# A change to a kernel

A Trainium2 kernel in raw Bass. Each change is traced through the code before it is run; then its result is given, and at the end why.

## The inputs

The reference program's inputs, by name, type and shape:

~~~text
L0_attn_x: float32 [2, 4096, 512]
L0_attn_time_maa_x: float32 [512]
L0_attn_time_maa: float32 [4, 1, 1, 512]
L0_attn_maa_w1: float32 [128, 512]
L0_attn_maa_w2: float32 [4, 32, 512]
L0_attn_decay_w1: float32 [64, 512]
L0_attn_decay_w2: float32 [64, 512]
L0_attn_aaa_w1: float32 [16, 512]
L0_attn_aaa_w2: float32 [16, 512]
L0_attn_kkk_w1: float32 [16, 512]
L0_attn_kkk_w2: float32 [16, 512]
L0_attn_gate_w1: float32 [128, 512]
L0_attn_gate_w2: float32 [128, 512]
L0_attn_ma_w1: float32 [16, 512]
L0_attn_ma_w2: float32 [16, 512]
L0_attn_mk_w1: float32 [16, 512]
L0_attn_mk_w2: float32 [16, 512]
L0_attn_time_decay: float32 [512]
L0_attn_time_faaaa: float32 [512]
L0_attn_time_aaaaa: float32 [512]
L0_attn_time_misc_a: float32 [512]
L0_attn_time_misc_k: float32 [512]
L0_attn_Wr: float32 [512, 512]
L0_attn_Wk: float32 [512, 512]
L0_attn_Wv: float32 [512, 512]
L0_attn_Wo: float32 [512, 512]
L0_attn_ln_w: float32 [512]
L0_attn_ln_b: float32 [512]
L0_ffn_weight_q: int8 [512, 512]
L0_ffn_weight_scale: float32 [512]
L0_ffn_bias: float32 [512]
~~~

## The kernel

This version passes the check below. Parts that the changes do not touch are left out, as marked.

~~~python
from contextlib import ExitStack
import concourse.bass as bass
from concourse import mybir
F32 = mybir.dt.float32
BF16 = mybir.dt.bfloat16
I8 = mybir.dt.int8
ALU = mybir.AluOpType
ACT = mybir.ActivationFunctionType
AX = mybir.AxisListType
P = 128
HS = 32
CHUNK = 32
HALF = CHUNK // 2
TB = 64
DECAY_SCALE = -0.6065306597126334
LN_EPS = 1e-5
GN_EPS = 64e-5
KK_FLOOR = 1e-24
SIG_FLOOR = 2.0 ** -60
SS_SCALE = 2.0 ** 20
LN_SS_SCALE = 20 * 0.6931471805599453
Q_EPS = 1e-6
ROUND = 1.5 * 2.0 ** 23
ONE_ROW = 96
def count(i, per_tile, k):
    return i * per_tile + k
def rwkv_ffn_kernel(nc, a, out):
    B, T, C = a["x"].shape
    KB = C // P
    QH = P // HS
    NC = TB // CHUNK
    G = KB * B * NC
    GS = KB * B
    TOK = B * TB
    W = KB * TOK
    NT = T // TB
    assert TOK == P and W == 512 and C % P == 0
    with ExitStack() as ctx:
        def sb(name, shape, dt=F32):
            return ctx.enter_context(nc.sbuf_tensor(name, shape, dt))
        def sem(name):
            return ctx.enter_context(nc.semaphore(name))
# ... lines 43 to 51 left out
        DEC, AAA, MA, KKK, MK = range(5)
# ... lines 53 to 55 left out
        ffn_scale, ffn_bias = sb("ffn_scale", [P, C]), sb("ffn_bias", [P, C])
        ident = sb("ident", [P, P])
        ident_bf = sb("ident_bf", [P, P], BF16)
        ident32 = sb("ident32", [P, HS])
        head_ones = sb("head_ones", [P, P])
        head_avg = sb("head_avg", [P, P])
        head_center = sb("head_center", [P, P])
# ... lines 63 to 67 left out
        chunk_reset = sb("chunk_reset", [P, W], BF16)
        one_row = sb("one_row", [P, 1])
        minus_half = sb("minus_half", [P, 1])
        gn_eps = sb("gn_eps", [P, 1])
        ss_shift = sb("ss_shift", [P, 1])
        xin = sb("xin", [P, C])
        bn1, mv1, rs1 = sb("bn1", [P, 6]), sb("mv1", [P, 2]), sb("rs1", [P, 2])
        xn = sb("xn", [P, C])
        xT = sb("xT", [P, KB, B, TB + 1])
        xx = sb("xx", [P, KB, B, TB])
        mix = sb("mix", [P, KB, B, TB])
# ... lines 79 to 94 left out
        aq = sb("aq", [P, G, 2, CHUNK])
        bt, kt = sb("bt", [P, G, CHUNK]), sb("kt", [P, G, CHUNK])
        vT, bT, kT = (sb(n, [P, G, HS]) for n in ("vT", "bT", "kT"))
        pm = sb("pm", [P, G, 2, CHUNK])
# ... lines 99 to 104 left out
        u_sb = sb("u_sb", [P, GS, HS])
        state = [sb(f"state{n}", [P, GS, HS]) for n in range(2)]
        s_sum = sb("s_sum", [P, GS, HS])
        xres = sb("xres", [P, C])
        y_sb, yc, ysq = sb("y_sb", [P, W]), sb("yc", [P, W]), sb("ysq", [P, W])
        gn_rstd = sb("gn_rstd", [P, W])
        bn2, mv2, rs2 = sb("bn2", [P, 6]), sb("mv2", [P, 2]), sb("rs2", [P, 2])
        x2n = sb("x2n", [P, C])
        qs = sb("qs", [P, 3])
# ... lines 114 to 117 left out
        banks = [ctx.enter_context(nc.psum_tensor(f"bank{n}", [P, 512], F32)) for n in range(8)]
        fb, rb = banks[:4], banks[4:]
        (loaded, x_loaded, res_loaded, stored, zeroed, pool_const, dve_const, const_done) = (
            sem(n) for n in ("loaded", "x_loaded", "res_loaded", "stored", "zeroed", "pool_const",
                             "dve_const", "const_done"))
        (p_xT, p_lo, p_xm, p_hid, p_z, p_a, p_ma, p_mk, p_k, p_kkk, p_ss, p_v, p_r, p_rk, p_g) = (
            sem(f"p_{n}") for n in "xT lo xm hid z a ma mk k kkk ss v r rk g".split())
        (v_st1, v_xn, v_xx, v_mix, v_xm, v_sigc, v_w, v_cum, v_pl, v_kk, v_ss, v_kkn, v_a, v_b, v_k1,
         v_wm, v_k, v_q, v_rkv, v_tr) = (
            sem(f"v_{n}") for n in
            "st1 xn xx mix xm sigc w cum pl kk ss kkn a b k1 wm k q rkv tr".split())
        (a_carry, a_xT, a_lo, a_hid, a_z, a_sig, a_a, a_ma, a_mk, a_k, a_sq, a_lnsig, a_p, a_pinv,
         a_lnss, a_rn, a_ew, a_v, a_g) = (
            sem(f"a_{n}") for n in
            "carry xT lo hid z sig a ma mk k sq lnsig p pinv lnss rn ew v g".split())
        g_rs1, g_xm, g_k2, g_k3, g_k4, g_b0, g_rk = (
            sem(f"g_{n}") for n in "rs1 xm k2 k3 k4 b0 rk".split())
        (p_sb, p_sk, p_p1, p_l2, p_l3, p_t3, p_et, p_t, p_rhs, p_u, p_s, p_y) = (
            sem(f"p_{n}") for n in "sb sk p1 l2 l3 t3 et t rhs u s y".split())
        (v_pm, v_mt, v_km, v_p1T, v_t1, v_p2T, v_t2, v_p3T, v_t3, v_t3T, v_t, v_ssum, v_state) = (
            sem(f"v_{n}") for n in "pm mt km p1T t1 p2T t2 p3T t3 t3T t ssum state".split())
        a_p1, a_p2, a_p3, a_et, a_rhs, a_u = (sem(f"a_{n}") for n in "p1 p2 p3 et rhs u".split())
        g_pt, g_et, g_t0 = (sem(f"g_{n}") for n in "pt et t0".split())
        p_yc, p_var, p_o, p_qT, p_ffn = (sem(f"p_{n}") for n in "yc var o qT ffn".split())
        (v_z1, v_z2, v_yg, v_x2, v_st2, v_x2n, v_qs, v_q1, v_q2, v_ffn) = (
            sem(f"v_{n}") for n in "z1 z2 yg x2 st2 x2n qs q1 q2 ffn".split())
        a_y, a_yc, a_ysq, a_lnv, a_rstd, a_qT = (
            sem(f"a_{n}") for n in "y yc ysq lnv rstd qT".split())
        g_z3, g_rs2, g_x2b, g_out = (sem(f"g_{n}") for n in "z3 rs2 x2b out".split())
        x_tiles = a["x"].rearrange("b (n t) c -> n b t c", t=TB)
        out_tiles = out.rearrange("b (n t) c -> n b t c", t=TB)
# ... lines 149 to 161 left out
        LIN = 64
        assert R1 <= LIN and LIN + 2 * R2 <= ONE_ROW
        RG = a["maa_w2"].shape[1]
# ... lines 165 to 180 left out
        ALL_LOADED = 16 * (len(plain_loads) + len(padded_loads))
        N_ZEROED = 4
        block = ctx.enter_context(nc.Block())
        def groups_of(c):
            return [(kb * B + b, (kb * B + b) * NC + c) for kb in range(KB) for b in range(B)]
        def quad(h):
            return slice(HS * h, HS * h + HS)
        @block.sync
        def _(sp):
            def load_x(i):
                sp.wait_ge(v_xn, count(i, 1, 0))
                for b in range(B):
                    sp.dma_start(xin[b * TB:(b + 1) * TB, :], x_tiles[i, b]).then_inc(x_loaded, 16)
            def load_residual(m):
                sp.wait_ge(g_x2b, count(m, 1, 0))
                sp.wait_ge(v_x2n, count(m, 1, 0))
                for b in range(B):
                    sp.dma_start(xres[b * TB:(b + 1) * TB, :], x_tiles[m, b]).then_inc(res_loaded, 16)
            def store(m):
                sp.wait_ge(g_out, count(m, 1, 1))
                for b in range(B):
                    sp.dma_start(out_tiles[m, b], o_sb[b * TB:(b + 1) * TB, :]).then_inc(stored, 16)
            for b in range(B):
                sp.dma_start(xin[b * TB:(b + 1) * TB, :], x_tiles[0, b]).then_inc(x_loaded, 16)
            for dst, src in plain_loads:
                sp.dma_start(dst, src).then_inc(loaded, 16)
            sp.wait_ge(zeroed, N_ZEROED)
            for dst, src in padded_loads:
                sp.dma_start(dst, src).then_inc(loaded, 16)
            for b in range(B):
                sp.dma_start(xres[b * TB:(b + 1) * TB, :], x_tiles[0, b]).then_inc(res_loaded, 16)
            load_x(1)
            with sp.Fori(2, NT) as i:
                load_x(i)
                store(i - 2)
# ... lines 216 to 218 left out
            store(NT - 1)
            sp.wait_ge(stored, 32 * NT)
        @block.gpsimd
        def _(pool):
            steps = [0]
            def then(ins):
                steps[0] += 1
                ins.then_inc(pool_const, 1)
                pool.wait_ge(pool_const, steps[0])
            pool.memset(w_maa2[:], 0.0).then_inc(zeroed, 1)
            pool.memset(w_hwa[:], 0.0).then_inc(zeroed, 1)
            pool.memset(w_hk[:], 0.0).then_inc(zeroed, 1)
            pool.memset(w2[:], 0.0).then_inc(zeroed, 1)
            for t in (ident, ident_bf, ident32, head_ones, one_row, state[0], xT):
                then(pool.memset(t[:], 0.0))
            for t in (mask_b, mask_k, mask_half_T, mask_cross_T, chunk_reset, pdec):
                then(pool.memset(t[:], 1.0))
            then(pool.memset(minus_half[:], -0.5))
            then(pool.memset(gn_eps[:], GN_EPS))
            then(pool.memset(ss_shift[:], 0.5 * LN_SS_SCALE))
            then(pool.memset(one_row[ONE_ROW:ONE_ROW + 1, :], 1.0))
            then(pool.memset(chunk_reset[:].rearrange("p (g t) -> p g t", t=CHUNK)[:, :, 0:1], 0.0))
            def keep(t, base, per_row, per_col, compare=ALU.is_ge, fill=0.0):
                then(pool.affine_select(out=t, in_=t, compare_op=compare, fill=fill, base=base,
                                        pattern=[[per_col, t.shape[1]]], channel_multiplier=per_row))
            keep(ident[:], 0, 1, -1, ALU.not_equal, 1.0)
            keep(ident_bf[:], 0, 1, -1, ALU.not_equal, 1.0)
            for h in range(QH):
                q = quad(h)
                then(pool.memset(head_ones[q, q], 1.0))
                keep(ident32[q, :], 0, 1, -1, ALU.not_equal, 1.0)
                keep(mask_k[q, 0, :], -1, -1, 1)
                keep(mask_k[q, 1, :], 0, -1, 1)
# ... lines 252 to 257 left out
                then(pool.memset(mask_cross_T[q, HALF:], 0.0))
            pool.memset(xT[:, :, :, 0:1], 0.0).then_inc(const_done, 1)
            def mul(out_, in0, in1):
                return nc.gpsimd.tensor_tensor(out_, in0, in1, ALU.mult)
            def add(out_, in0, in1):
                return nc.gpsimd.tensor_tensor(out_, in0, in1, ALU.add)
            def norm_rstd(i):
                pool.wait_ge(v_st1, count(i, 3, 3))
                nc.gpsimd.tensor_tensor(rs1[:, 1:2], rs1[:, 0:1], minus_half[:], ALU.pow).then_inc(g_rs1, 1)
            def mixed_inputs(i):
                for g in range(4):
                    pool.wait_ge(v_xm, count(i, 4, g + 1))
                    add(xm[g][:], xm[g][:], xT[:, :, :, 1:]).then_inc(g_xm, 1)
            def key_gate(i):
                pool.wait_ge(v_k1, count(i, 1, 1))
                nc.gpsimd.tensor_tensor(kmod[:], gma[:], kmod[:], ALU.subtract).then_inc(g_k2, 1)
                pool.wait_ge(g_k2, count(i, 1, 1))
                pool.wait_ge(a_k, count(i, 1, 1))
                mul(kmod[:], kmod[:], kraw[:]).then_inc(g_k3, 1)
                pool.wait_ge(v_kkn, count(i, 1, 1))
                mul(ga[:], ga[:], kk[:]).then_inc(g_b0, 1)
                pool.wait_ge(g_k3, count(i, 1, 1))
                pool.wait_ge(a_ew, count(i, 1, 1))
                mul(kmod[:], kmod[:], z[:]).then_inc(g_k4, 1)
            def bonus(i):
                pool.wait_ge(v_q, count(i, 1, 1))
                pool.wait_ge(v_k, count(i, 1, 1))
                mul(gmk[:].rearrange("p (g t) -> p g t", t=CHUNK), aq[:, :, 1, :], kt[:]).then_inc(g_rk, 1)
            def score_parts(m):
                pool.wait_ge(v_mt, count(m, 2, 2))
                pool.wait_ge(p_t, count(m, 1, 0))
                mul(pt[:], mt[:], mask_half_T[:].unsqueeze(1).to_broadcast([P, G, CHUNK])).then_inc(g_pt, 1)
                mul(et[:], mt[:], mask_cross_T[:].unsqueeze(1).to_broadcast([P, G, CHUNK])).then_inc(g_et, 1)
                pool.wait_ge(v_pm, count(m, 2, 2))
                pool.wait_ge(p_u, count(m, NC, 0))
                add(pw[:, :, 1, :], pm[:, :, 0, :],
                    ident32[:].unsqueeze(1).to_broadcast([P, G, CHUNK])).then_inc(g_t0, 1)
            def add_bonus(m):
                pool.wait_ge(v_z2, count(m, 1, 1))
                mul_in = yc[:]
                add(mul_in, mul_in, rkv[:]).then_inc(g_z3, 1)
            def norm2_rstd(m):
                pool.wait_ge(v_st2, count(m, 3, 3))
                nc.gpsimd.tensor_tensor(rs2[:, 1:2], rs2[:, 0:1], minus_half[:], ALU.pow).then_inc(g_rs2, 1)
            def finish(m):
                add(x2b[:], xres[:], ffn_bias[:]).then_inc(g_x2b, 1)
                pool.wait_ge(g_x2b, count(m, 1, 1))
                pool.wait_ge(v_ffn, count(m, 1, 1))
                add(o_sb[:], o_sb[:], x2b[:]).then_inc(g_out, 1)
            pool.wait_ge(loaded, ALL_LOADED)
# ... lines 308 to 325 left out
        def _(act):
            def run(out_, in_, func, **kw):
                return nc.scalar.activation(out_, in_, func, **kw)
            def front_transposed(i):
                act.wait_ge(g_xm, count(i, 4, 0))
                act.wait_ge(v_mix, count(i, 1, 0))
                run(xT[:, :, :, 0:1], xT[:, :, :, TB:TB + 1], ACT.Copy).then_inc(a_carry, 1)
                act.wait_ge(a_carry, count(i, 1, 1))
                act.wait_ge(p_xT, count(i, 1, 1))
                run(xT[:, :, :, 1:], fb[0][:].rearrange("p (k b t) -> p k b t", k=KB, b=B),
                    ACT.Copy).then_inc(a_xT, 1)
            def low_rank(i):
                act.wait_ge(p_lo, count(i, 1, 1))
                run(lo[:], fb[1][:, 0:TOK], ACT.Tanh).then_inc(a_lo, 1)
            def hidden(i):
                for n in range(2):
                    act.wait_ge(p_hid, count(i, 3, n + 1))
                    run(hid[n][0:LIN, :], fb[2 + n][0:LIN, 0:TOK], ACT.Tanh)
                    run(hid[n][LIN:, :], fb[2 + n][LIN:, 0:TOK], ACT.Identity,
                        bias=one_row[LIN:, :]).then_inc(a_hid, 1)
                act.wait_ge(p_hid, count(i, 3, 3))
                run(hid[2][:], fb[0][:, 0:TOK], ACT.Tanh).then_inc(a_hid, 1)
# ... lines 348 to 360 left out
            def keys(i):
                act.wait_ge(p_k, count(i, 1, 1))
                run(kraw[:], fb[1][:], ACT.Copy).then_inc(a_k, 1)
                act.wait_ge(v_kk, count(i, 1, 1))
                run(sq[:], kk[:], ACT.Square).then_inc(a_sq, 1)
            def decays(i):
                act.wait_ge(v_sigc, count(i, 1, 1))
                run(lnsig[:], lnsig[:], ACT.Ln).then_inc(a_lnsig, 1)
                act.wait_ge(v_cum, count(i, 1, 1))
                cum_c = cum[:].rearrange("p (g t) -> p g t", t=CHUNK)
                run(pdec[:, :, 1:], cum_c, ACT.Exp, scale=DECAY_SCALE).then_inc(a_p, 1)
                run(pinv[:], cum[:], ACT.Exp, scale=-DECAY_SCALE).then_inc(a_pinv, 1)
            def key_norm(i):
                act.wait_ge(v_ss, count(i, 1, 1))
                run(rn[:], rn[:], ACT.Ln, scale=SS_SCALE).then_inc(a_lnss, 1)
                act.wait_ge(a_lnss, count(i, 1, 1))
                run(rn[:], rn[:], ACT.Exp, scale=-0.5, bias=ss_shift[:]).then_inc(a_rn, 1)
            def values(i):
                act.wait_ge(p_v, count(i, 1, 1))
                act.wait_ge(v_tr, count(i, 3, 0))
                run(val[:], fb[0][:], ACT.Copy).then_inc(a_v, 1)
            def key_decay(i):
                act.wait_ge(v_wm, count(i, 1, 1))
                run(z[:], z[:], ACT.Exp).then_inc(a_ew, 1)
            def output_gate(i):
                act.wait_ge(p_g, count(i, 1, 1))
                act.wait_ge(v_yg, count(i, 1, 0))
                run(gate[:], fb[3][:], ACT.Copy).then_inc(a_g, 1)
            def two_banks(m, psum, done, mine, other):
                for n, bank in ((1, psum[1]), (0, psum[0])):
                    act.wait_ge(done, count(m, 2, 2))
                    if n == 0:
                        act.wait_ge(other, count(m, 2, 1))
                    run(pw[:, 8 * n:8 * n + 8, 0, :],
                        bank[:].rearrange("p (g j t) -> p g j t", j=2, t=CHUNK)[:, :, 0, :],
                        ACT.Copy).then_inc(mine, 1)
            def power1(m):
                act.wait_ge(p_p1, count(m, 1, 1))
                run(pw[:, :, 0, :], rb[0][:].rearrange("p (g t) -> p g t", t=CHUNK), ACT.Copy).then_inc(a_p1, 1)
            def cross(m):
                act.wait_ge(p_et, count(m, 1, 1))
                run(mt[:], rb[2][:].rearrange("p (g t) -> p g t", t=CHUNK), ACT.Copy).then_inc(a_et, 1)
            def chunk_step(m, c):
                act.wait_ge(p_rhs, count(m, NC, c + 1))
                run(rhs_sb[:], rb[0][:, 0:GS * HS].rearrange("p (g t) -> p g t", t=HS), ACT.Copy).then_inc(a_rhs, 1)
                act.wait_ge(p_u, count(m, NC, c + 1))
                run(u_sb[:], rb[1][:, 0:GS * HS].rearrange("p (g t) -> p g t", t=HS), ACT.Copy).then_inc(a_u, 1)
            def head_norm(m):
                act.wait_ge(p_y, count(m, NC, NC))
                run(y_sb[:], rb[3][:], ACT.Copy).then_inc(a_y, 1)
                act.wait_ge(p_yc, count(m, 1, 1))
                act.wait_ge(p_o, count(m, 1, 0))
                run(yc[:], rb[0][:], ACT.Copy).then_inc(a_yc, 1)
                run(ysq[:], rb[0][:], ACT.Square).then_inc(a_ysq, 1)
                act.wait_ge(p_var, count(m, 1, 1))
                run(gn_rstd[:], rb[1][:], ACT.Ln, bias=gn_eps[:]).then_inc(a_lnv, 1)
                act.wait_ge(a_lnv, count(m, 1, 1))
                run(gn_rstd[:], gn_rstd[:], ACT.Exp, scale=-0.5).then_inc(a_rstd, 1)
            def quantised(m):
                act.wait_ge(p_qT, count(m, 1, 1))
                run(qT[:], rb[1][:].bitcast(BF16)[:, 0:W].rearrange("p (k t) -> p k t", k=KB),
                    ACT.Copy).then_inc(a_qT, 1)
            act.wait_ge(loaded, ALL_LOADED)
            act.wait_ge(const_done, 2)
            front_transposed(0)
            low_rank(0)
# ... lines 427 to 434 left out
            with act.Fori(1, NT) as i:
# ... lines 436 to 446 left out
                values(i)
                for c in range(NC):
                    chunk_step(i - 1, c)
                key_decay(i)
# ... lines 451 to 456 left out
            cross(NT - 1)
            for c in range(NC):
                chunk_step(NT - 1, c)
            head_norm(NT - 1)
            quantised(NT - 1)
        @block.vector
        def _(dve):
            V = nc.vector
            def tt(out_, in0, in1, op):
                return V.tensor_tensor(out_, in0, in1, op)
            def by_chunk(t):
                return t[:].rearrange("p (g t) -> p g t", t=CHUNK)
            def norm_input(i):
                dve.wait_ge(x_loaded, count(i, 32, 32))
                V.bn_stats(bn1[:], xin[:]).then_inc(v_st1, 1)
                dve.wait_ge(v_st1, count(i, 3, 1))
                V.bn_aggr(mv1[:], bn1[:]).then_inc(v_st1, 1)
                dve.wait_ge(v_st1, count(i, 3, 2))
                V.tensor_scalar(rs1[:, 0:1], mv1[:, 1:2], LN_EPS, None, ALU.add).then_inc(v_st1, 1)
                dve.wait_ge(g_rs1, count(i, 1, 1))
                dve.wait_ge(p_xT, count(i, 1, 0))
                V.tensor_scalar(xn[:], xin[:], mv1[:, 0:1], rs1[:, 1:2], ALU.subtract,
                                ALU.mult).then_inc(v_xn, 1)
            def shift_mix(i):
                dve.wait_ge(a_xT, count(i, 1, 1))
                tt(xx[:], xT[:, :, :, 0:TB], xT[:, :, :, 1:], ALU.subtract).then_inc(v_xx, 1)
                dve.wait_ge(v_xx, count(i, 1, 1))
                dve.wait_ge(p_lo, count(i, 1, 0))
                for k in range(KB):
                    ins = V.scalar_tensor_tensor(mix[:, k], xx[:, k], maa_x[:, k:k + 1], xT[:, k, :, 1:],
                                                 ALU.mult, ALU.add)
                ins.then_inc(v_mix, 1)
            def mixed_inputs(i):
                readers = (p_hid, count(i, 3, 0)), (p_k, count(i, 1, 0)), (p_v, count(i, 1, 0)), \
                    (p_r, count(i, 1, 0))
                for n, g in enumerate((1, 2, 3, 0)):
                    dve.wait_ge(p_xm, count(i, 4, n + 1))
                    dve.wait_ge(*readers[n])
                    bank = fb[(2 + n) % 4]
                    for k in range(KB):
                        ins = V.scalar_tensor_tensor(
                            xm[n][:, k], bank[:, k * TOK:(k + 1) * TOK].rearrange("p (b t) -> p b t", b=B),
                            maa[:, g, k:k + 1], xx[:, k], ALU.add, ALU.mult)
                    ins.then_inc(v_xm, 1)
            def removal_keys(i):
                dve.wait_ge(p_kkk, count(i, 1, 1))
                dve.wait_ge(a_k, count(i, 1, 1))
                tt(kk[:], fb[2][:], kraw[:], ALU.add).then_inc(v_kk, 1)
            def decays(i):
                dve.wait_ge(a_sig, count(i, 1, 1))
                V.tensor_scalar(lnsig[:], sig[:], SIG_FLOOR, None, ALU.max).then_inc(v_sigc, 1)
                V.tensor_tensor_scan(cum[:], chunk_reset[:], sig[:], 0.0, ALU.mult, ALU.add).then_inc(v_cum, 1)
                dve.wait_ge(a_lnsig, count(i, 1, 1))
                tt(z[:], z[:], lnsig[:], ALU.min).then_inc(v_w, 1)
                dve.wait_ge(v_w, count(i, 1, 1))
                dve.wait_ge(a_mk, count(i, 1, 1))
                V.scalar_tensor_tensor(z[:], z[:], -0.5, gmk[:], ALU.add, ALU.mult).then_inc(v_wm, 1)
            def key_norm(i):
                dve.wait_ge(p_ss, count(i, 1, 1))
                V.tensor_scalar(rn[:], fb[3][:], KK_FLOOR, None, ALU.max).then_inc(v_ss, 1)
                dve.wait_ge(a_ma, count(i, 1, 1))
                V.scalar_tensor_tensor(kmod[:], gma[:], -1.0, ga[:], ALU.add, ALU.mult).then_inc(v_k1, 1)
                dve.wait_ge(a_rn, count(i, 1, 1))
                tt(kk[:], kk[:], rn[:], ALU.mult).then_inc(v_kkn, 1)
            def removal_scaled(i):
                dve.wait_ge(g_b0, count(i, 1, 1))
                dve.wait_ge(a_pinv, count(i, 1, 1))
                dve.wait_ge(p_sb, count(i, 2, 0))
                V.scalar_tensor_tensor(bt[:], by_chunk(ga), -1.0, by_chunk(pinv), ALU.mult,
                                       ALU.mult).then_inc(v_b, 1)
                dve.wait_ge(g_k4, count(i, 1, 1))
                dve.wait_ge(p_sk, count(i, 2, 0))
                tt(kt[:], by_chunk(kmod), by_chunk(pinv), ALU.mult).then_inc(v_k, 1)
            def queries(i):
                dve.wait_ge(p_y, count(i, NC, 0))
                tt(aq[:, :, 0, :], by_chunk(kk), pdec[:, :, 0:CHUNK], ALU.mult).then_inc(v_a, 1)
                V.tensor_copy(plast[:].unsqueeze(2), pdec[:, :, CHUNK:]).then_inc(v_pl, 1)
                dve.wait_ge(p_r, count(i, 1, 1))
                tt(aq[:, :, 1, :], fb[1][:].rearrange("p (g t) -> p g t", t=CHUNK), pdec[:, :, 1:],
                   ALU.mult).then_inc(v_q, 1)
                dve.wait_ge(a_v, count(i, 1, 1))
                V.transpose(vT[:], by_chunk(val)).then_inc(v_tr, 1)
                dve.wait_ge(v_b, count(i, 1, 1))
                V.transpose(bT[:], bt[:]).then_inc(v_tr, 1)
                dve.wait_ge(v_k, count(i, 1, 1))
                V.transpose(kT[:], kt[:]).then_inc(v_tr, 1)
                dve.wait_ge(p_rk, count(i, 1, 1))
                dve.wait_ge(g_z3, count(i, 1, 0))
                tt(rkv[:], fb[2][:], val[:], ALU.mult).then_inc(v_rkv, 1)
            def scores_b(m):
                dve.wait_ge(a_et, count(m, 1, 0))
                dve.wait_ge(p_t, count(m, 1, 0))
                for n in range(2):
                    dve.wait_ge(p_sb, count(m, 2, n + 1))
                    s = rb[n][:].rearrange("p (g j t) -> p g j t", j=2, t=CHUNK)
                    g = slice(8 * n, 8 * n + 8)
                    V.transpose(mt[:, g, :], s[:, :, 0, :]).then_inc(v_mt, 1)
                    tt(pm[:, g, :, :].rearrange("p g j t -> p g (j t)"), rb[n][:].rearrange("p (g j) -> p g j", j=2 * CHUNK),
                       mask_b[:].rearrange("p j t -> p (j t)").unsqueeze(1).to_broadcast([P, 8, 2 * CHUNK]),
                       ALU.mult).then_inc(v_pm, 1)
            def scores_k(m):
                for n in range(2):
                    dve.wait_ge(p_sk, count(m, 2, n + 1))
                    g = slice(8 * n, 8 * n + 8)
                    tt(km[:, g, :, :].rearrange("p g j t -> p g (j t)"),
                       rb[2 + n][:].rearrange("p (g j) -> p g j", j=2 * CHUNK),
                       mask_k[:].rearrange("p j t -> p (j t)").unsqueeze(1).to_broadcast([P, 8, 2 * CHUNK]),
                       ALU.mult).then_inc(v_km, 1)
            def power1(m):
                dve.wait_ge(a_p1, count(m, 1, 1))
                V.transpose(pt[:], pw[:, :, 0, :]).then_inc(v_p1T, 1)
            def two_banks(m, psum, done, mine, other):
                for n in range(2):
                    dve.wait_ge(done, count(m, 2, 2))
                    if n == 1:
                        dve.wait_ge(other, count(m, 2, 1))
                    g = slice(8 * n, 8 * n + 8)
                    tt(pw[:, g, 1, :], psum[n][:].rearrange("p (g j t) -> p g j t", j=2, t=CHUNK)[:, :, 1, :],
                       pw[:, g, 1, :], ALU.add).then_inc(mine, 1)
            def transpose_power(m, ready, done):
                dve.wait_ge(ready, count(m, 2, 2))
                V.transpose(pt[:], pw[:, :, 0, :]).then_inc(done, 1)
            def half_inverse(m):
                dve.wait_ge(p_t3, count(m, 1, 1))
                tt(pw[:, :, 1, :], rb[1][:].rearrange("p (g t) -> p g t", t=CHUNK), pw[:, :, 1, :],
                   ALU.add).then_inc(v_t3, 1)
                dve.wait_ge(v_t3, count(m, 1, 1))
                V.transpose(pt[:], pw[:, :, 1, :]).then_inc(v_t3T, 1)
            def inverse(m):
                dve.wait_ge(p_t, count(m, 1, 1))
                tt(pw[:, :, 1, :], rb[3][:].rearrange("p (g t) -> p g t", t=CHUNK), pw[:, :, 1, :],
                   ALU.add).then_inc(v_t, 1)
            def chunk_step(m, c):
                dve.wait_ge(p_s, count(m, NC, c + 1))
                tt(s_sum[:], rb[2][:, 0:GS * HS].rearrange("p (g t) -> p g t", t=HS), state[c % 2][:],
                   ALU.add).then_inc(v_ssum, 1)
                dve.wait_ge(v_ssum, count(m, NC, c + 1))
                pl = plast[:].rearrange("p (g c) -> p g c", c=NC)[:, :, c:c + 1].to_broadcast([P, GS, HS])
                tt(state[(c + 1) % 2][:], s_sum[:], pl, ALU.mult).then_inc(v_state, 1)
            def head_norm(m):
                dve.wait_ge(a_rstd, count(m, 1, 1))
                dve.wait_ge(a_yc, count(m, 1, 1))
                tt(yc[:], yc[:], gn_rstd[:], ALU.mult).then_inc(v_z1, 1)
                dve.wait_ge(v_z1, count(m, 1, 1))
                for k in range(KB):
                    c = slice(k * TOK, (k + 1) * TOK)
                    ins = V.tensor_scalar(yc[:, c], yc[:, c], ln_w[:, k:k + 1], ln_b[:, k:k + 1], ALU.mult,
                                          ALU.add)
                ins.then_inc(v_z2, 1)
            def gate_heads(m):
                dve.wait_ge(g_z3, count(m, 1, 1))
                dve.wait_ge(a_g, count(m, 1, 1))
                tt(yc[:], yc[:], gate[:], ALU.mult).then_inc(v_yg, 1)
            def residual(m):
                dve.wait_ge(p_o, count(m, 1, 1))
                dve.wait_ge(res_loaded, count(m, 32, 32))
                tt(xres[:], rb[0][:], xres[:], ALU.add).then_inc(v_x2, 1)
                dve.wait_ge(v_x2, count(m, 1, 1))
                V.bn_stats(bn2[:], xres[:]).then_inc(v_st2, 1)
                dve.wait_ge(v_st2, count(m, 3, 1))
                V.bn_aggr(mv2[:], bn2[:]).then_inc(v_st2, 1)
                dve.wait_ge(v_st2, count(m, 3, 2))
                V.tensor_scalar(rs2[:, 0:1], mv2[:, 1:2], LN_EPS, None, ALU.add).then_inc(v_st2, 1)
            def quantise(m):
                dve.wait_ge(g_rs2, count(m, 1, 1))
                V.tensor_scalar(x2n[:], xres[:], mv2[:, 0:1], rs2[:, 1:2], ALU.subtract, ALU.mult).then_inc(v_x2n, 1)
                dve.wait_ge(v_x2n, count(m, 1, 1))
                V.tensor_reduce(qs[:, 0:1], x2n[:], AX.X, ALU.max, apply_absolute_value=True).then_inc(v_qs, 1)
                dve.wait_ge(v_qs, count(m, 3, 1))
                V.tensor_scalar(qs[:, 1:2], qs[:, 0:1], Q_EPS, 1.0 / 127.0, ALU.max, ALU.mult).then_inc(v_qs, 1)
                dve.wait_ge(v_qs, count(m, 3, 2))
                V.reciprocal(qs[:, 2:3], qs[:, 1:2]).then_inc(v_qs, 1)
                dve.wait_ge(v_qs, count(m, 3, 3))
                V.tensor_scalar(x2n[:], x2n[:], qs[:, 2:3], ROUND, ALU.mult, ALU.add).then_inc(v_q1, 1)
                dve.wait_ge(v_q1, count(m, 1, 1))
                V.tensor_scalar(q_bf[:], x2n[:], ROUND, 127.0, ALU.subtract, ALU.min).then_inc(v_q2, 1)
            def feed_forward(m):
                dve.wait_ge(p_ffn, count(m, 1, 1))
                dve.wait_ge(stored, count(m, 32, 0))
                V.scalar_tensor_tensor(o_sb[:], rb[2][:], qs[:, 1:2], ffn_scale[:], ALU.mult,
                                       ALU.mult).then_inc(v_ffn, 1)
            dve.wait_ge(loaded, ALL_LOADED)
            dve.wait_ge(const_done, 1)
            V.tensor_copy(w_ffn[:], w_ffn_i8[:])
            for k in range(KB):
                V.tensor_scalar(head_f[:, k, :], head_ones[:], faaaa[:, k:k + 1], None, ALU.mult)
            V.tensor_scalar(head_avg[:], head_ones[:], 1.0 / HS, None, ALU.mult).then_inc(dve_const, 1)
            dve.wait_ge(dve_const, 1)
            tt(head_center[:], ident[:], head_avg[:], ALU.subtract).then_inc(const_done, 1)
            norm_input(0)
            shift_mix(0)
# ... lines 648 to 653 left out
            with dve.Fori(1, NT) as i:
# ... lines 655 to 668 left out
                inverse(i - 1)
                for c in range(NC):
                    chunk_step(i - 1, c)
                removal_scaled(i)
# ... lines 673 to 686 left out
            inverse(NT - 1)
            for c in range(NC):
                chunk_step(NT - 1, c)
            head_norm(NT - 1)
# ... lines 691 to 695 left out
        def _(pe):
            mm = nc.tensor.matmul
            def full(bank, weights, x, n=TOK):
                for ob in range(weights.shape[2] // P):
                    for k in range(KB):
                        ins = mm(bank[:, ob * n:(ob + 1) * n], weights[:, k, ob * P:(ob + 1) * P],
                                 x[:, k].rearrange("p b t -> p (b t)"), start=(k == 0), stop=(k == KB - 1))
                return ins
            def second(bank, weights, hidden):
                for ob in range(KB):
                    ins = mm(bank[:, ob * TOK:(ob + 1) * TOK], weights[:, ob * P:(ob + 1) * P], hidden[:],
                             start=True, stop=True)
                return ins
            def systems(groups):
                return [(n, g, quad(h)) for n, g in groups for h in range(QH)]
            def fixed_wait():
                pe.wait_ge(const_done, 2)
            all_groups = [(g, g) for g in range(G)]
            def transposed_input(i):
                pe.wait_ge(v_xn, count(i, 1, 1))
                pe.wait_ge(a_v, count(i, 1, 0))
                for k in range(KB):
                    ins = nc.tensor.transpose(fb[0][:, k * TOK:(k + 1) * TOK], xn[:, k * P:(k + 1) * P], ident[:])
                ins.then_inc(p_xT, 1)
            def low_rank(i):
                pe.wait_ge(v_mix, count(i, 1, 1))
                pe.wait_ge(v_q, count(i, 1, 0))
                full(fb[1], w_maa1, mix).then_inc(p_lo, 1)
            def mixed_inputs(i):
                pe.wait_ge(a_lo, count(i, 1, 1))
                pe.wait_ge(v_rkv, count(i, 1, 0))
                pe.wait_ge(a_g, count(i, 1, 0))
                for n, g in enumerate((1, 2, 3, 0)):
                    second(fb[(2 + n) % 4], w_maa2[:, g, :], lo).then_inc(p_xm, 1)
            def hidden(i):
                for n, (x, w) in enumerate(((xm[0], w_hwa), (xm[1], w_hk), (xm[3], w_gate1))):
                    pe.wait_ge(g_xm, count(i, 4, (1, 2, 4)[n]))
                    full(fb[(2 + n) % 4], w, x).then_inc(p_hid, 1)
            def gates(i):
                pe.wait_ge(a_hid, count(i, 3, 1))
                second(fb[1], w2[:, DEC, :], hid[0]).then_inc(p_z, 1)
                second(fb[2], w2[:, AAA, :], hid[0]).then_inc(p_a, 1)
                pe.wait_ge(a_hid, count(i, 3, 2))
                second(fb[3], w2[:, MA, :], hid[0]).then_inc(p_ma, 1)
                pe.wait_ge(a_hid, count(i, 3, 3))
                second(fb[0], w2[:, MK, :], hid[1]).then_inc(p_mk, 1)
            def keys(i):
                pe.wait_ge(a_sig, count(i, 1, 1))
                full(fb[1], w_k, xm[1]).then_inc(p_k, 1)
                pe.wait_ge(a_a, count(i, 1, 1))
                second(fb[2], w2[:, KKK, :], hid[1]).then_inc(p_kkk, 1)
            def key_norm(i):
                pe.wait_ge(a_sq, count(i, 1, 1))
                pe.wait_ge(a_ma, count(i, 1, 1))
                mm(fb[3][:], head_ones[:], sq[:], start=True, stop=True).then_inc(p_ss, 1)
            def values(i):
                pe.wait_ge(a_mk, count(i, 1, 1))
                full(fb[0], w_v, xm[2]).then_inc(p_v, 1)
            def queries(i):
                pe.wait_ge(a_k, count(i, 1, 1))
                full(fb[1], w_r, xm[3]).then_inc(p_r, 1)
            def output_gate(i):
                pe.wait_ge(v_ss, count(i, 1, 1))
                second(fb[3], w_gate2, hid[2]).then_inc(p_g, 1)
            def bonus(i):
                pe.wait_ge(g_rk, count(i, 1, 1))
                pe.wait_ge(v_kk, count(i, 1, 1))
                for k in range(KB):
                    c = slice(k * TOK, (k + 1) * TOK)
                    ins = mm(fb[2][:, c], head_f[:, k, :], gmk[:, c], start=True, stop=True)
                ins.then_inc(p_rk, 1)
            def scores(m, keys_, ready, psum, freed, done):
                pe.wait_ge(*ready)
                for sem_, value in freed:
                    pe.wait_ge(sem_, value)
                fixed_wait()
                for n, g, q in systems(all_groups):
                    ins = mm(psum[n // 8][q, 64 * (n % 8):64 * (n % 8) + 64], keys_[q, g, :],
                             aq[q, g].rearrange("p j t -> p (j t)"), start=True, stop=True)
                    if n % 8 == 7 and q.start == P - HS:
                        ins.then_inc(done, 1)
            def scores_b(m):
                pe.wait_ge(v_b, count(m, 1, 1))
                pe.wait_ge(v_x2, count(m, 1, 0))
                scores(m, bt, (v_q, count(m, 1, 1)), rb[0:2], [(a_qT, count(m, 1, 0))], p_sb)
            def scores_k(m):
                pe.wait_ge(v_k, count(m, 1, 1))
                scores(m, kt, (v_ffn, count(m, 1, 0)), rb[2:4], [(a_y, count(m, 1, 0))], p_sk)
            def power1(m):
                pe.wait_ge(g_pt, count(m, 1, 1))
                pe.wait_ge(v_pm, count(m, 2, 1))
                pe.wait_ge(v_pm, count(m, 2, 2))
                fixed_wait()
                for n, g, q in systems(all_groups):
                    ins = mm(rb[0][q, HS * n:HS * n + HS], pt[q, g, :], pm[q, g, 0, :], start=True, stop=True)
                ins.then_inc(p_p1, 1)
            def square_and_apply(m, ready, psum, freed, done):
                for sem_, value in (*ready, *freed):
                    pe.wait_ge(sem_, value)
                fixed_wait()
                for n, g, q in systems(all_groups):
                    ins = mm(psum[n // 8][q, 64 * (n % 8):64 * (n % 8) + 64], pt[q, g, :],
                             pw[q, g].rearrange("p j t -> p (j t)"), start=True, stop=True)
                ins.then_inc(done, 2)
            def power2(m):
                square_and_apply(m, [(v_p1T, count(m, 1, 1)), (g_t0, count(m, 1, 1))], rb[1:3],
                                 [(v_km, count(m, 2, 1))], p_l2)
            def power3(m):
                square_and_apply(m, [(v_p2T, count(m, 1, 1)), (v_t1, count(m, 2, 2))], (rb[3], rb[0]),
                                 [(v_km, count(m, 2, 2)), (a_p1, count(m, 1, 1))], p_l3)
            def product(bank, left, right):
                for n, g, q in systems(all_groups):
                    ins = mm(bank[q, HS * n:HS * n + HS], left[q, g, :], right(q, g), start=True, stop=True)
                return ins
            def half_inverse(m):
                pe.wait_ge(v_p3T, count(m, 1, 1))
                pe.wait_ge(v_t2, count(m, 2, 2))
                fixed_wait()
                product(rb[1], pt, lambda q, g: pw[q, g, 1, :]).then_inc(p_t3, 1)
            def cross(m):
                pe.wait_ge(g_et, count(m, 1, 1))
                pe.wait_ge(v_t3, count(m, 1, 1))
                fixed_wait()
                product(rb[2], et, lambda q, g: pw[q, g, 1, :]).then_inc(p_et, 1)
            def inverse(m):
                pe.wait_ge(a_et, count(m, 1, 1))
                pe.wait_ge(v_t3T, count(m, 1, 1))
                pe.wait_ge(a_p3, count(m, 2, 2))
                fixed_wait()
                product(rb[3], pt, lambda q, g: mt[q, g, :]).then_inc(p_t, 1)
            def chunk_step(m, c, between):
                old = state[c % 2]
                pe.wait_ge(v_tr, count(m, 3, 3))
                pe.wait_ge(v_state, count(m, NC, c))
                fixed_wait()
                for n, g, q in systems(groups_of(c)):
                    o = rb[0][q, HS * n:HS * n + HS]
                    mm(o, km[q, g, 0, :], vT[q, g, :], start=True, stop=False)
                    ins = mm(o, aq[q, g, 0, :], old[q, n, :], start=False, stop=True)
                ins.then_inc(p_rhs, 1)
                between[0]()
                pe.wait_ge(v_t, count(m, 1, 1))
                pe.wait_ge(a_rhs, count(m, NC, c + 1))
                fixed_wait()
                for n, g, q in systems(groups_of(c)):
                    ins = mm(rb[1][q, HS * n:HS * n + HS], pw[q, g, 1, :], rhs_sb[q, n, :], start=True, stop=True)
                ins.then_inc(p_u, 1)
                between[1]()
                pe.wait_ge(a_u, count(m, NC, c + 1))
                fixed_wait()
                for n, g, q in systems(groups_of(c)):
                    o = rb[2][q, HS * n:HS * n + HS]
                    mm(o, bT[q, g, :], u_sb[q, n, :], start=True, stop=False)
                    ins = mm(o, kT[q, g, :], vT[q, g, :], start=False, stop=True)
                ins.then_inc(p_s, 1)
                for n, g, q in systems(groups_of(c)):
                    o = rb[3][q, g * CHUNK:(g + 1) * CHUNK]
                    mm(o, old[q, n, :], aq[q, g, 1, :], start=True, stop=False)
                    mm(o, u_sb[q, n, :], pm[q, g, 1, :], start=False, stop=False)
                    ins = mm(o, vT[q, g, :], km[q, g, 1, :], start=False, stop=True)
                ins.then_inc(p_y, 1)
            def head_norm(m):
                pe.wait_ge(a_y, count(m, 1, 1))
                mm(rb[0][:], head_center[:], y_sb[:], start=True, stop=True).then_inc(p_yc, 1)
                pe.wait_ge(a_ysq, count(m, 1, 1))
                mm(rb[1][:], head_avg[:], ysq[:], start=True, stop=True).then_inc(p_var, 1)
            def project_out(m):
                pe.wait_ge(v_yg, count(m, 1, 1))
                for k in range(KB):
                    ins = mm(rb[0][:], yc[:, k * TOK:(k + 1) * TOK], w_o[:, k, :], start=(k == 0), stop=(k == KB - 1))
                ins.then_inc(p_o, 1)
            def feed_forward(m):
                pe.wait_ge(v_q2, count(m, 1, 1))
                pe.wait_ge(a_lnv, count(m, 1, 1))
                for k in range(KB):
                    ins = nc.tensor.transpose(rb[1][:].bitcast(BF16)[:, k * TOK:(k + 1) * TOK],
                                              q_bf[:, k * P:(k + 1) * P], ident_bf[:])
                ins.then_inc(p_qT, 1)
                pe.wait_ge(a_qT, count(m, 1, 1))
                pe.wait_ge(v_ssum, count(m, NC, NC))
                for k in range(KB):
                    ins = mm(rb[2][:], qT[:, k, :], w_ffn[:, k, :], start=(k == 0), stop=(k == KB - 1))
                ins.then_inc(p_ffn, 1)
            def nothing():
                pass
            pe.wait_ge(loaded, ALL_LOADED)
            pe.wait_ge(const_done, 2)
            transposed_input(0)
            low_rank(0)
# ... lines 885 to 909 left out
                values(i)
                chunk_step(i - 1, 0, (nothing, nothing))
                queries(i)
                chunk_step(i - 1, 1, (nothing, nothing))
                head_norm(i - 1)
                bonus(i)
                project_out(i - 1)
                output_gate(i)
                feed_forward(i - 1)
            scores_b(NT - 1)
            scores_k(NT - 1)
            power1(NT - 1)
            power2(NT - 1)
            power3(NT - 1)
            half_inverse(NT - 1)
            cross(NT - 1)
            inverse(NT - 1)
            for c in range(NC):
                chunk_step(NT - 1, c, (nothing, nothing))
            head_norm(NT - 1)
            project_out(NT - 1)
            feed_forward(NT - 1)
def kernel(**inputs):
# ... lines 933 to 935 left out
    def turned(v):
        return np.ascontiguousarray(np.asarray(v).T)
    def by_channel(v):
        v = np.asarray(v)
        v = v.reshape(*v.shape[:-1], v.shape[-1] // P, P)
        return np.ascontiguousarray(np.moveaxis(v, -1, 0))
# ... lines 942 to 956 left out
    for n, v in laid.items():
        arrays[f"in_{n}"] = v
        args[n] = nc.dram_tensor(f"in_{n}", v.shape, mybir.dt.from_np(v.dtype), kind="ExternalInput").ap()
    out = nc.dram_tensor("out", laid["x"].shape, F32, kind="ExternalOutput").ap()
# ... lines 961 to 964 left out
~~~

## The check

Each version is built for the chip and then run in the instruction-level simulator with its race detector on. The run must end, and the outputs must be finite and agree with the reference within bounds. A version can fail by a data race, a semaphore race, a deadlock, NaN or inf, wrong values, a read of memory that it has not written, or a refusal by the build. The simulator fills memory that was never written with NaN and refuses most reads of bytes that still belong to an earlier tile.

## Change 1, to the kernel above

~~~diff
--- before.py
+++ after.py
@@ -192,6 +192,7 @@
                 for b in range(B):
                     sp.dma_start(xin[b * TB:(b + 1) * TB, :], x_tiles[i, b]).then_inc(x_loaded, 16)
             def load_residual(m):
+                sp.wait_ge(stored, count(m, 32, 0))
                 sp.wait_ge(g_x2b, count(m, 1, 0))
                 sp.wait_ge(v_x2n, count(m, 1, 0))
                 for b in range(B):
@@ -229,7 +230,8 @@
             pool.memset(w_hwa[:], 0.0).then_inc(zeroed, 1)
             pool.memset(w_hk[:], 0.0).then_inc(zeroed, 1)
             pool.memset(w2[:], 0.0).then_inc(zeroed, 1)
-            for t in (ident, ident_bf, ident32, head_ones, one_row, state[0], xT):
+            pool.memset(state[0][:], 0.0).then_inc(v_state, 1)
+            for t in (ident, ident_bf, ident32, head_ones, one_row, xT):
                 then(pool.memset(t[:], 0.0))
             for t in (mask_b, mask_k, mask_half_T, mask_cross_T, chunk_reset, pdec):
                 then(pool.memset(t[:], 1.0))
@@ -285,11 +287,9 @@
                 mul(gmk[:].rearrange("p (g t) -> p g t", t=CHUNK), aq[:, :, 1, :], kt[:]).then_inc(g_rk, 1)
             def score_parts(m):
                 pool.wait_ge(v_mt, count(m, 2, 2))
-                pool.wait_ge(p_t, count(m, 1, 0))
                 mul(pt[:], mt[:], mask_half_T[:].unsqueeze(1).to_broadcast([P, G, CHUNK])).then_inc(g_pt, 1)
                 mul(et[:], mt[:], mask_cross_T[:].unsqueeze(1).to_broadcast([P, G, CHUNK])).then_inc(g_et, 1)
                 pool.wait_ge(v_pm, count(m, 2, 2))
-                pool.wait_ge(p_u, count(m, NC, 0))
                 add(pw[:, :, 1, :], pm[:, :, 0, :],
                     ident32[:].unsqueeze(1).to_broadcast([P, G, CHUNK])).then_inc(g_t0, 1)
             def add_bonus(m):
@@ -409,7 +409,6 @@
                 act.wait_ge(p_y, count(m, NC, NC))
                 run(y_sb[:], rb[3][:], ACT.Copy).then_inc(a_y, 1)
                 act.wait_ge(p_yc, count(m, 1, 1))
-                act.wait_ge(p_o, count(m, 1, 0))
                 run(yc[:], rb[0][:], ACT.Copy).then_inc(a_yc, 1)
                 run(ysq[:], rb[0][:], ACT.Square).then_inc(a_ysq, 1)
                 act.wait_ge(p_var, count(m, 1, 1))
@@ -470,6 +469,7 @@
                 dve.wait_ge(x_loaded, count(i, 32, 32))
                 V.bn_stats(bn1[:], xin[:]).then_inc(v_st1, 1)
                 dve.wait_ge(v_st1, count(i, 3, 1))
+                V.memset(rs1[:], 0.0)
                 V.bn_aggr(mv1[:], bn1[:]).then_inc(v_st1, 1)
                 dve.wait_ge(v_st1, count(i, 3, 2))
                 V.tensor_scalar(rs1[:, 0:1], mv1[:, 1:2], LN_EPS, None, ALU.add).then_inc(v_st1, 1)
@@ -544,8 +544,6 @@
                 dve.wait_ge(g_z3, count(i, 1, 0))
                 tt(rkv[:], fb[2][:], val[:], ALU.mult).then_inc(v_rkv, 1)
             def scores_b(m):
-                dve.wait_ge(a_et, count(m, 1, 0))
-                dve.wait_ge(p_t, count(m, 1, 0))
                 for n in range(2):
                     dve.wait_ge(p_sb, count(m, 2, n + 1))
                     s = rb[n][:].rearrange("p (g j t) -> p g j t", j=2, t=CHUNK)
@@ -614,6 +612,7 @@
                 dve.wait_ge(v_x2, count(m, 1, 1))
                 V.bn_stats(bn2[:], xres[:]).then_inc(v_st2, 1)
                 dve.wait_ge(v_st2, count(m, 3, 1))
+                V.memset(rs2[:], 0.0)
                 V.bn_aggr(mv2[:], bn2[:]).then_inc(v_st2, 1)
                 dve.wait_ge(v_st2, count(m, 3, 2))
                 V.tensor_scalar(rs2[:, 0:1], mv2[:, 1:2], LN_EPS, None, ALU.add).then_inc(v_st2, 1)
@@ -632,7 +631,6 @@
                 V.tensor_scalar(q_bf[:], x2n[:], ROUND, 127.0, ALU.subtract, ALU.min).then_inc(v_q2, 1)
             def feed_forward(m):
                 dve.wait_ge(p_ffn, count(m, 1, 1))
-                dve.wait_ge(stored, count(m, 32, 0))
                 V.scalar_tensor_tensor(o_sb[:], rb[2][:], qs[:, 1:2], ffn_scale[:], ALU.mult,
                                        ALU.mult).then_inc(v_ffn, 1)
             dve.wait_ge(loaded, ALL_LOADED)
@@ -708,8 +706,10 @@
                 return ins
             def systems(groups):
                 return [(n, g, quad(h)) for n, g in groups for h in range(QH)]
-            def fixed_wait():
-                pe.wait_ge(const_done, 2)
+            turns = pe.alloc_register("turns")
+            pe.reg_mov(turns, 0)
+            def hold():
+                pe.reg_add(turns, turns, 1)
             all_groups = [(g, g) for g in range(G)]
             def transposed_input(i):
                 pe.wait_ge(v_xn, count(i, 1, 1))
@@ -764,11 +764,9 @@
                     c = slice(k * TOK, (k + 1) * TOK)
                     ins = mm(fb[2][:, c], head_f[:, k, :], gmk[:, c], start=True, stop=True)
                 ins.then_inc(p_rk, 1)
-            def scores(m, keys_, ready, psum, freed, done):
+            def scores(m, keys_, ready, psum, done):
                 pe.wait_ge(*ready)
-                for sem_, value in freed:
-                    pe.wait_ge(sem_, value)
-                fixed_wait()
+                hold()
                 for n, g, q in systems(all_groups):
                     ins = mm(psum[n // 8][q, 64 * (n % 8):64 * (n % 8) + 64], keys_[q, g, :],
                              aq[q, g].rearrange("p j t -> p (j t)"), start=True, stop=True)
@@ -776,23 +774,22 @@
                         ins.then_inc(done, 1)
             def scores_b(m):
                 pe.wait_ge(v_b, count(m, 1, 1))
-                pe.wait_ge(v_x2, count(m, 1, 0))
-                scores(m, bt, (v_q, count(m, 1, 1)), rb[0:2], [(a_qT, count(m, 1, 0))], p_sb)
+                scores(m, bt, (v_q, count(m, 1, 1)), rb[0:2], p_sb)
             def scores_k(m):
                 pe.wait_ge(v_k, count(m, 1, 1))
-                scores(m, kt, (v_ffn, count(m, 1, 0)), rb[2:4], [(a_y, count(m, 1, 0))], p_sk)
+                scores(m, kt, (v_q, count(m, 1, 1)), rb[2:4], p_sk)
             def power1(m):
                 pe.wait_ge(g_pt, count(m, 1, 1))
                 pe.wait_ge(v_pm, count(m, 2, 1))
                 pe.wait_ge(v_pm, count(m, 2, 2))
-                fixed_wait()
+                hold()
                 for n, g, q in systems(all_groups):
                     ins = mm(rb[0][q, HS * n:HS * n + HS], pt[q, g, :], pm[q, g, 0, :], start=True, stop=True)
                 ins.then_inc(p_p1, 1)
             def square_and_apply(m, ready, psum, freed, done):
                 for sem_, value in (*ready, *freed):
                     pe.wait_ge(sem_, value)
-                fixed_wait()
+                hold()
                 for n, g, q in systems(all_groups):
                     ins = mm(psum[n // 8][q, 64 * (n % 8):64 * (n % 8) + 64], pt[q, g, :],
                              pw[q, g].rearrange("p j t -> p (j t)"), start=True, stop=True)
@@ -810,24 +807,24 @@
             def half_inverse(m):
                 pe.wait_ge(v_p3T, count(m, 1, 1))
                 pe.wait_ge(v_t2, count(m, 2, 2))
-                fixed_wait()
+                hold()
                 product(rb[1], pt, lambda q, g: pw[q, g, 1, :]).then_inc(p_t3, 1)
             def cross(m):
                 pe.wait_ge(g_et, count(m, 1, 1))
                 pe.wait_ge(v_t3, count(m, 1, 1))
-                fixed_wait()
+                hold()
                 product(rb[2], et, lambda q, g: pw[q, g, 1, :]).then_inc(p_et, 1)
             def inverse(m):
                 pe.wait_ge(a_et, count(m, 1, 1))
                 pe.wait_ge(v_t3T, count(m, 1, 1))
                 pe.wait_ge(a_p3, count(m, 2, 2))
-                fixed_wait()
+                hold()
                 product(rb[3], pt, lambda q, g: mt[q, g, :]).then_inc(p_t, 1)
             def chunk_step(m, c, between):
                 old = state[c % 2]
                 pe.wait_ge(v_tr, count(m, 3, 3))
-                pe.wait_ge(v_state, count(m, NC, c))
-                fixed_wait()
+                pe.wait_ge(v_state, 1 + count(m, NC, c))
+                hold()
                 for n, g, q in systems(groups_of(c)):
                     o = rb[0][q, HS * n:HS * n + HS]
                     mm(o, km[q, g, 0, :], vT[q, g, :], start=True, stop=False)
@@ -836,13 +833,13 @@
                 between[0]()
                 pe.wait_ge(v_t, count(m, 1, 1))
                 pe.wait_ge(a_rhs, count(m, NC, c + 1))
-                fixed_wait()
+                hold()
                 for n, g, q in systems(groups_of(c)):
                     ins = mm(rb[1][q, HS * n:HS * n + HS], pw[q, g, 1, :], rhs_sb[q, n, :], start=True, stop=True)
                 ins.then_inc(p_u, 1)
                 between[1]()
                 pe.wait_ge(a_u, count(m, NC, c + 1))
-                fixed_wait()
+                hold()
                 for n, g, q in systems(groups_of(c)):
                     o = rb[2][q, HS * n:HS * n + HS]
                     mm(o, bT[q, g, :], u_sb[q, n, :], start=True, stop=False)
@@ -916,6 +913,7 @@
                 project_out(i - 1)
                 output_gate(i)
                 feed_forward(i - 1)
+            pe.wait_ge(v_ffn, NT - 1)
             scores_b(NT - 1)
             scores_k(NT - 1)
             power1(NT - 1)
~~~

### Trace

1. The hunks in order.
 - `load_residual(m)` gains a wait `stored >= 32m`.
 - `state[0]` is cleared by a Pool memset that increments `v_state`, and leaves the `then` list.
 - Pool `score_parts` loses `p_t >= m` (before writing `pt`, `et`) and `p_u >= 2m` (before writing `pw[:, :, 1, :]`).
 - ACT `head_norm` loses `p_o >= m` before `yc`.
 - DVE gains memsets of `rs1` and `rs2`.
 - DVE `scores_b` loses `a_et` and `p_t` before `mt` and `pm`.
 - DVE `feed_forward` loses `stored >= 32m` before `o_sb`.
 - PE `fixed_wait` becomes a register add.
 - PE `scores` loses its freed list: `a_qT` for `rb[0:2]` and `a_y` for `rb[2:4]`; `scores_b` also loses its wait on `v_x2`, and in `scores_k` the ready wait `v_ffn` becomes `v_q`.
 - The `v_state` wait becomes `1 + count(m, NC, c)`.
 - A wait `v_ffn >= NT - 1` appears after the PE loop.

2. `o_sb` against the store. DVE writes `o_sb` for tile m in `feed_forward(m)`, and the DMA of `store(m-1)` reads it. Does anything still order them? `residual(m)` runs earlier on DVE and waits `res_loaded >= 32m + 32`. Those increments come from `load_residual(m)`, issued only after `stored >= 32m`. With m = 1: `stored >= 32` means both DMAs of `store(0)` landed. With m = 0 there is no earlier store. The DMA full-count rule holds: no store beyond m-1 can have been issued while SP sits at that wait, provided `load_residual(m)` follows `store(m-1)` on SP.

3. Can SP deadlock there? Inside the loop `load_x(i)` and `store(i - 2)` are printed, and lines 216 to 218 are left out. A `load_residual(i-1)` after the printed `store(i - 2)` waits `stored >= 32(i-1)`, exactly what stores 0 to i-2 give. For i = 2 that is 32. The final store is printed after the gap. `g_out` for tile m-1 needs `v_ffn` of m-1, which needs nothing from residual m. No cycle appears in the printed lines.

4. `v_state`. The Pool memset gives 1. PE at m = 0, c = 0 waits 1. Could a DVE increment meet it? DVE's first `v_state` follows `p_s >= 1`, which PE raises only after this wait, so only Pool's increment can. At c = 1 the wait is 2: Pool plus one DVE update. At m = 1, c = 0 it is 3, and at the last tile, c = 1, it is 2(NT-1)+2. Each is unambiguous. DVE reads `state[0]` after `p_s`, so after PE saw the memset, and DVE's later write to `state[0]` at c = 1 is behind the same chain. The `steps` count in `then` falls by one together with its increment, so its waits still match.

5. Pool writes of `pt` and `et`. The previous readers are PE `inverse(m-1)` and `cross(m-1)`. Pool waits `v_mt >= 2m+2`, from DVE `scores_b(m)`. DVE had earlier executed `inverse(m-1)` with `dve.wait_ge(p_t, count(m, 1, 1))`, for m-1 meaning `p_t >= m`. So `v_mt` carries `p_t`, and PE `cross` precedes `inverse` in matmul order. DVE's own write of `mt` is behind that same wait, and PE `inverse(m-1)` itself waited `a_et >= m`. Pool's reads of `mt` for m-1 precede `g_pt` and `g_et`, which PE waited on. Closed.

6. Pool write of `pw[:, :, 1, :]`. The last PE reader is the `p_u` matmul of `chunk_step(m-1, 1)`. DVE `chunk_step(m-1, 1)` waits `p_s >= 2m`, raised by later matmuls; TensorE matmuls complete in program order by the Trainium skill's TensorE page. DVE then reaches `scores_b(m)`, whose `v_pm >= 2m+2` Pool awaits. `p_sb` of tile m also comes after those matmuls. Closed.

7. ACT write of `yc`. The reader is PE `project_out(m-1)`. ACT waits `p_yc >= m+1`, from `head_norm(m)`, issued after `project_out(m-1)` on PE, and matmuls complete in order. DVE `residual(m-1)` also waits `p_o >= m`, and its later products feed the chain to `p_y` of tile m. Closed.

8. `rs1` memset. Does it wipe a live value? `rs1[:, 1:2]` of tile i-1 is read by the `xn` instruction; the memset for tile i follows `x_loaded >= 32i+32`, whose DMAs waited `v_xn >= i`. For i = 1, `load_x(1)` waits `v_xn >= 1`. After the memset come `bn_aggr`, a wait on it, then the write to `rs1[:, 0:1]`. Is the un-incremented memset finished by then? VectorE is strict FIFO, and one intervening op plus a semaphore on that op separates them. Pool writes column 1 only after `v_st1 >= 3i+3`. The value is refilled before use. `rs2` is alike: its old reader is followed by `dve.wait_ge(v_x2n, ...)`, and Pool refills after `v_st2 >= 3m+3`. Both are fp32 SBUF operands, legal on VectorE.

9. PE `scores_b(m)` writes `rb[0]` and `rb[1]`. The old readers are DVE `residual(m-1)` and ACT `quantised(m-1)`. PE `feed_forward(m-1)` ran before and waited `v_q2 >= m` (after DVE's own `v_x2 >= m` wait) and `a_qT >= m`. Both bank reads are covered. `rb[3]` in `scores_k(m)`: PE `head_norm(m-1)` waited `a_y >= m`.

10. `scores_k(m)` writes `rb[2]`; the old reader is DVE `feed_forward(m-1)`, reported by `v_ffn >= m`. The replacement `v_q >= m+1` comes from trip m, where DVE can raise it before `feed_forward(m-1)`, so it does not cover the read. What else does? After the loop, `pe.wait_ge(v_ffn, NT - 1)` covers m = NT-1. Inside the loop, trip i writes `rb[2]` for m = i-1 against `feed_forward(i-2)`, done in DVE trip i-1. `transposed_input(i)` waits `v_xn >= i+1`, raised by `norm_input(i)` in DVE trip i, after `feed_forward(i-2)`. If that call stands before `scores_k(i-1)`, the read is ordered. For i = 2: `v_xn >= 3` follows `feed_forward(0)`. PE's loop head is left out. By line count, 885 to 909 hold nine prologue calls, the loop line and fifteen calls: seven front and eight recurrent ones. Their order is not visible; the front of tile i starting the trip is the natural one, but this stays open.

11. `hold`. All `fixed_wait` calls tested `const_done >= 2`, already waited on by PE before `transposed_input(0)`, and the semaphore never falls. The register add touches only PE's own `turns`, set by `reg_mov` first, and no value is built from it. Systems matmuls use row tile h and output quadrant h, so concurrent row tiles do not share a bank × quadrant. The Trainium skill does not say the satisfied wait orders anything.

12. Weighing. The removed waits are implied by other printed waits or by matmul order, and the moved memset has an unambiguous count. The riskiest access is `scores_k` on `rb[2]`: closed after the loop by `pe.wait_ge(v_ffn, NT - 1)` and inside it by `pe.wait_ge(v_xn, count(i, 1, 1))` if that call leads the trip. Failing that, it would be a data race on the bank. The forecast is a pass.

Verdict before the run: it passes the check (chance of passing: 83 in 100).

### Result

The version passed the check.

## Why change 1 passed

A near version failed with a data race:

~~~text
PsumBankConflict: PSUM bank conflict (core 0): PE WRITE(bank6) and the earlier DVE READ(bank6) both use PSUM bank 6, partitions 0-31, and nothing orders them: the earlier instruction is DVE instruction #5153 and engine PE is only synchronized with DVE instructions through #5152.
[cut]
~~~

From that version to this one:

~~~diff
--- before.py
+++ after.py
@@ -193,7 +193,7 @@
                     sp.dma_start(xin[b * TB:(b + 1) * TB, :], x_tiles[i, b]).then_inc(x_loaded, 16)
             def load_residual(m):
+                sp.wait_ge(stored, count(m, 32, 0))
                 sp.wait_ge(g_x2b, count(m, 1, 0))
                 sp.wait_ge(v_x2n, count(m, 1, 0))
-                sp.wait_ge(stored, count(m, 32, 0))
                 for b in range(B):
                     sp.dma_start(xres[b * TB:(b + 1) * TB, :], x_tiles[m, b]).then_inc(res_loaded, 16)
@@ -914,4 +914,5 @@
                 output_gate(i)
                 feed_forward(i - 1)
+            pe.wait_ge(v_ffn, NT - 1)
             scores_b(NT - 1)
             scores_k(NT - 1)
~~~

The weakest place is `scores_k`, whose `(v_ffn, count(m, 1, 0))` became `(v_q, count(m, 1, 1))`. It writes `rb[2]`, which is `banks[6]`, and DVE `feed_forward(m-1)` reads that bank. After the loop, PE has waited on `v_q2` of tile NT-2, but that increment precedes the DVE read. `v_q >= NT` does not report the read either.

`pe.wait_ge(v_ffn, NT - 1)` does: `v_ffn` rises once per tile, so NT-1 means that the reads of tiles 0 to NT-2 are complete.

The near version lacks that line. Its message names a PE write of bank6, an earlier DVE read #5153, and synchronisation only through #5152. Likely #5153 is the `scalar_tensor_tensor` of `feed_forward(NT - 2)` and #5152 the `q_bf` write that raises `v_q2`.

Inside the loop, `transposed_input(i)` waits `v_xn >= i+1`. This likely covers the read of `feed_forward(i-2)`, if PE calls it before `scores_k(i-1)`; those lines are left out.

The deciding rule comes from the message: a bank access by one engine must be ordered after another engine's earlier access. The PSUM page also gives it, per bank and quadrant.

On a chip. No chip run of this version is shown, and a pass in the simulator leaves that open.

The trace in hindsight. The forecast was right, and step 10 decided it: it named `rb[2]`, the DVE `feed_forward` reader, the insufficient `v_q` and the line that closes the tail. The near run supports that finding. 

Steps 3 and 10 rested on left-out lines. Step 3 assumed that `load_residual(i-1)` follows the printed `store(i - 2)`. Step 10 guessed the head of the PE loop; its sum of 9 + 1 + 15 = 25 fits the gap from 885 to 909 but does not fix the order of the calls. The pass settles, for the simulator, that SP does not deadlock and that the loop's `rb[2]` write is ordered. It does not show which wait does the latter.

To carry over. When a wait for a bank's last reader is dropped because another wait in the loop implies it, check the copy of the code after the loop too, where that other wait is no longer executed; an earlier increment from the same engine does not cover the read.
